# A change to a kernel

A Trainium2 kernel in raw Bass. Each change is traced through the code before it is run; then its result is given, and at the end why.

## The inputs

From the reference program:

~~~python
kernel_name = 'mk_decoder_preln_d1_seqx_r4_3ccc3a'
~~~

The reference program's inputs, by name, type and shape:

~~~text
x: float32 [16, 128, 1024]
ctx_4096: float32 [16, 128, 1024]
L0_attn_w_q_down: float32 [1024, 384]
L0_attn_w_q_up_nope: float32 [384, 4096]
L0_attn_w_q_up_rope: float32 [384, 2048]
L0_attn_w_kv_down: float32 [1024, 128]
L0_attn_w_k_rope: float32 [1024, 64]
L0_attn_w_uk: float32 [4096, 128]
L0_attn_w_uv: float32 [4096, 128]
L0_attn_w_out: float32 [4096, 1024]
L0_ffn_k0: bool [1024, 1024]
L0_ffn_s0: float32 []
L0_ffn_k1: bool [1024, 1024]
L0_ffn_s1: float32 []
L0_ffn_k2: bool [1024, 1024]
L0_ffn_s2: float32 []
~~~

## The kernel

This version passes the check below. Parts that the changes do not touch are left out, as marked.

~~~python
from contextlib import ExitStack
import numpy as np
import concourse.bass as bass
from concourse import mybir
F32 = mybir.dt.float32
F32R = mybir.dt.float32r
U8 = mybir.dt.uint8
I32 = mybir.dt.int32
ACT = mybir.ActivationFunctionType
ALU = mybir.AluOpType
AX_X = mybir.AxisListType.X
P = 128
BATCHES, SEQ, D = 16, 128, 1024
TOKENS = BATCHES * SEQ
KT = D // P
HEADS, QL, KVL, DN, DR, DV = 32, 384, 128, 128, 64, 128
QT = QL // P
HALF = DR // 2
QUAD = P // HALF
QUADS = HEADS // QUAD
PAIR = 2
CH = 512
CHUNKS = TOKENS // CH
BPC = CH // SEQ
# ... lines 25 to 28 left out
SCORE_SCALE = float(1.0 / np.sqrt(np.float32(DN + DR)))
MASKED = -1e30
HEAD_W = QL + KVL + KVL + D
# ... lines 32 to 36 left out
def as_f32(ap):
    return ap.bitcast(F32)
# ... lines 39 to 42 left out
def decoder(nc, a, scratch, out_d):
    x, w_down, w_heads, w_rope, context, signs, consts = (
        a["x"], a["w_down"], a["w_heads"], a["w_rope"], a["context"], a["signs"], a)
    tok_d, wabs_d, wvo_d, wqr_d, parts_d, x1_d, x2_d = scratch
    STEPS, UNITS, ROPES = 8, 4, CPG
    LAYERS, HID = 3, 2 * KT
# ... lines 49 to 67 stand in the diff
    USES_PREPARED, USES_OPENING, USES_FULL, USES_SWITCH, USES_LATER = 8, 10, 24, 14, 12
    ctx = ExitStack()
    with ctx:
        TABLES, HOME, ALL = 0, 2688, 212832
# ... lines 72 to 75 left out
        def home(offset, name, shape, dt=F32):
            return at(HOME + offset, name, shape, dt)
        ident, mask, cos, sin, k_tab = (at(TABLES + 512 * i, name, [P, SEQ]) for i, name in enumerate(
# ... lines 79 to 82 left out
        eps, power = limits[:, 0:1], limits[:, 4:8]
# ... lines 84 to 102 left out
        proj_hi = home(198656, "ab_proj_hi", [P, CH], F32R)
        ring_low = [home(200928 + 4 * ITEM_B * i, f"ab_low{i}", [P, ITEM_B], F32R) for i in range(2)]
# ... lines 105 to 111 stand in the diff
        hT_lo = home(188416, "pj_hT_lo", [P, SLICES, CH], F32R)
        k_rot = home(194560, "pj_k_rot", [DR, CH])
        k_sin = home(196608, "pj_k_sin", [DR, CH])
# ... lines 115 to 121 stand in the diff
        cr_qT = [home(o, f"cr_qT{i}", [P, KT, P]) for i, o in enumerate((20480, 24576))]
        cr_probs = [home(198656 + 512 * i, f"cr_probs{i}", [P, SEQ]) for i in range(2)]
# ... lines 124 to 126 left out
        cr_var, cr_rstd, cr_shift, cr_nmax, cr_total, cr_rtotal = (
            home(65728 + 64 * i, f"cr_{n}", [P, BATCHES]) for i, n in enumerate(
                ("var", "rstd", "shift", "nmax", "total", "rtotal")))
# ... lines 130 to 142 left out
        ff_var, ff_rstd, scale, scale2 = (home(209344 + 32 * i, f"ff_{n}", [P, BPC]) for i, n in enumerate(
# ... lines 144 to 147 left out
        def sem(name):
            return ctx.enter_context(nc.semaphore(name))
        qbank = [bank(f"at_qbank{i}") for i in range(2)]
# ... lines 151 to 155 left out
        prep_turned = outb[1]
        cr_turned, cr_out = qbank, [turned, value]
# ... lines 158 to 168 stand in the diff
        kv_raw_ready, kt_hi = sem("pj_kv_raw_ready"), sem("pj_kt_hi")
        kr_hi, kr_lo = sem("pj_kr_hi"), sem("pj_kr_lo")
# ... lines 171 to 194 left out
        cr_hn_ready, cr_turn_ready, cr_turn_taken, cr_score_ready, cr_max_ready, cr_exp_ready, cr_rtotal_ready = (
            sem(f"cr_{n}") for n in ("hn_ready", "turn_ready", "turn_taken", "score_ready", "max_ready", "exp_ready",
# ... lines 197 to 199 left out
        x2_out = [sem(f"cr_x2_out{c}") for c in range(CHUNKS)]
# ... lines 201 to 204 left out
        ff_x_in = [sem(f"ff_x_in{c}") for c in range(CHUNKS)]
        y_out = [sem(f"ff_y_out{c}") for c in range(CHUNKS)]
# ... lines 207 to 225 left out
        AHEAD, ITEMS = 5, 6
        CUT = {0: 0, 5: 1, 6: 2, 7: 3}
# ... lines 228 to 233 stand in the diff
        TILES_IN_CROSS = {8: 0, 9: 1, 10: 2, 11: 3}
        NORMS = list(NORMS_IN_LAST.values()) + list(NORMS_IN_CROSS.values())
        norm_at = {b: n for n, b in enumerate(NORMS)}
# ... lines 237 to 270 left out
        def _(sp):
            def load_pair(q, pair, i):
                sp.dma_start(ring[i][:, 0:2 * ITEM_A].rearrange("p (h n) -> p h n", h=2),
                             w_heads[q][:, 2 * pair:2 * pair + 2, 0:ITEM_A]).then_inc(ring_in[i], 16)
            def load_head(q, h, i):
                sp.dma_start(ring[i][:], w_heads[q][:, h, ITEM_A:HEAD_W]).then_inc(ring_in[i], 16)
            def load_raw_rope(q):
                sp.dma_start(wqr_raw, w_rope[q]).then_inc(wqr_raw_in, 16)
            def relayout(m, c):
                sp.wait_ge(rope_lo, 2 * (ROPES * m + c + 1))
                sp.dma_start(parts_d[c], as_f32(rope_parts[:])).then_inc(parts_out[c], 16)
                sp.wait_ge(parts_out[c], 16 * (m + 1))
                of = parts_d[c].rearrange("(h p) j n -> j p h n", h=QUAD)
                for j in range(4):
                    sp.dma_start(as_f32(qrope[c][j * HALF:(j + 1) * HALF]), of[j]).then_inc(qrope_in[c], 16)
            def load_tokens(c, lo, hi, done):
                sp.dma_start(as_f32(tok[:, c, lo:hi]), tok_d[c][:, lo:hi]).then_inc(done[c], 16)
            def load_x(g, c):
                sp.dma_start(acc[:, BPC * c:BPC * (c + 1), :], x_chunks[CPG * g + c]).then_inc(acc_in[c], 16)
            def store_x1(g, c):
                sp.dma_start(x1_chunks[c], acc[:, BPC * c:BPC * (c + 1), :]).then_inc(x1_out[c], 16)
            def store_wabs(q, p, uses):
                sp.wait_ge(q_taken, uses)
                sp.dma_start(wabs_d[q][:, p], as_f32(wabs[p][:]).rearrange("p a n -> p (a n)")).then_inc(wabs_out[p], 16)
            def store_wvo(q, p, uses):
                sp.wait_ge(q_taken, uses)
                sp.dma_start(wvo_d[q][:, p], as_f32(wvo[p][:]).rearrange("p a n -> p (a n)")).then_inc(wvo_out[p], 16)
            def store_wqr(q):
                sp.wait_ge(wqr_lo, q + 1)
                sp.dma_start(wqr_d[q], as_f32(wqr[:]).rearrange("p a n -> p (a n)")).then_inc(wqr_out, 16)
            def load_wabs(q, p):
                sp.dma_start(as_f32(wabs[p][:]).rearrange("p a n -> p (a n)"), wabs_d[q][:, p]).then_inc(wabs_in[p], 16)
            def load_wvo(q, p):
                sp.dma_start(as_f32(wvo[p][:]).rearrange("p a n -> p (a n)"), wvo_d[q][:, p]).then_inc(wvo_in[p], 16)
# ... lines 305 to 368 stand in the diff
                relayout(0, 1)
            def full_quad(q):
                parts, uses = 2 * (AHEAD + ITEMS * q), first_use(q)
                sp.wait_ge(ab_mm, parts)
                load_pair(q + 1, 0, 0)
# ... lines 374 to 457 left out
            def load_context(b):
                sp.dma_start(cr_ctx[b % 4][:], context[b]).then_inc(cr_ctx_in[b % 4], 16)
# ... lines 460 to 473 left out
            for to, of in ((sign_mul[:], consts["sign_mul"]), (sign_add[:], consts["sign_add"]),
                           (scale[:, 0:LAYERS], a["scales"])):
                sp.dma_start(to, of).then_inc(ff_const_in, 16)
# ... lines 477 to 508 left out
            c = CHUNKS - 1
            for t in range(BPC):
                for n in range(2):
                    cols = slice(n * CH, (n + 1) * CH)
                    sp.wait_ge(ff_summed, 2 * (BPC * c + t) + n + 1)
                    sp.dma_start(out_chunks[c][:, t, cols], ff_x[c % 2][:, t, cols]).then_inc(y_out[c], 16)
            sp.wait_ge(y_out[CHUNKS - 2], 16)
# ... lines 516 to 536 stand in the diff
            def project(i, m, k):
# ... lines 538 to 552 stand in the diff
                        pe.wait_ge(q_taken, taken + h)
                    at = h * ITEM_A
                    for k in range(QT):
                        ins = pe.matmul(qbank[(use + h) % 2][:, k * P:(k + 1) * P],
# ... lines 557 to 564 left out
            def absorb_half(m, s, n, i, use, taken):
                pe.wait_ge(w_lo_done, cuts(m, s, n))
# ... lines 567 to 617 left out
            def values(m, s, group):
                _, c = place(s)
# ... lines 620 to 629 left out
            def output(m, s, bl):
                pair, _ = place(s)
                for n in range(2):
                    pe.wait_ge(added, 4 * (STEPS * m + s) + 2 * bl + n + 1)
                    for h in range(PAIR):
                        at = slice((bl * PAIR + h) * SEQ, (bl * PAIR + h + 1) * SEQ)
                        cols = slice(h * D + n * CH, h * D + (n + 1) * CH)
                        ins = three_passes(pe, outb[n][:], val_hi[s % 2][:, at], val_lo[s % 2][:, at],
                                           wvo[pair][:, 0, cols], wvo[pair][:, 1, cols],
                                           h == 0, h == PAIR - 1)
# ... lines 640 to 662 stand in the diff
                                absorb_head(n, 4 + 2 * n, 3 + 2 * n)
                            elif what == "rope":
# ... lines 665 to 668 left out
            def opening():
                first = USES_PREPARED
                turn_kv(N - 1)
                pe.wait_ge(down_taken, 5 * (N - 1) + QT)
# ... lines 673 to 677 left out
                pe.wait_ge(down_taken, 5 * N)
                turn(0, 0)
                latent(1, 1, first + 7, first + 6)
                values(0, 0, 0)
# ... lines 682 to 688 stand in the diff
                if s + 1 < end:
                    turn(m, s + 1)
# ... lines 691 to 693 left out
                pair, _ = place(s)
# ... lines 695 to 723 left out
                if part:
                    what, _, _, at = part
# ... lines 726 to 751 left out
            def cross_probs(b):
# ... lines 753 to 755 left out
                pe.transpose(cr_pT, cr_probs[b % 2][:], ident[:]).then_inc(cr_pT_ready, 1)
# ... lines 757 to 790 left out
            def feed_hidden(c, layer):
                of = (c + layer) % 2
# ... lines 793 to 810 left out
            def feed_output(c, t):
                rows = slice(t * P, (t + 1) * P)
# ... lines 813 to 844 left out
        @block.scalar
# ... lines 846 to 863 stand in the diff
                               ACT.Copy).then_inc(cq_hi, 1)
            def keys(i):
                act.wait_ge(down_ready, 5 * i + 4)
                act.activation(kv_raw[:], down[3], ACT.Copy).then_inc(kv_raw_ready, 1)
                if i >= CPG:
                    act.wait_ge(key_out[i % CPG], 16)
                act.activation(tok[:, i % CPG, KT_HI:KT_HI + CH], down[3], ACT.Copy,
                               scale=SCORE_SCALE).then_inc(kt_hi, 1)
            def rope_keys(i):
                act.wait_ge(rot_ready, i + 1)
                act.activation(tok[0:DR, i % CPG, KR_HI:KR_HI + CH], k_rot[:], ACT.Copy)
                act.activation(tok[DR:P, i % CPG, KR_HI:KR_HI + CH], k_rot[:], ACT.Copy).then_inc(kr_hi, 1)
            def kv_values(i):
                act.wait_ge(prep_turn_ready, turn_at["kv", i] + 1)
                act.activation(tok[:, i % CPG, KV_HI:KV_HI + CH], prep_turned[:], ACT.Copy).then_inc(prep_turn_hi, 1)
            def take_pair(p, use, part):
                for h in range(2):
                    act.wait_ge(ab_mm, part + h + 1)
                    act.activation(wabs[p][:, 0, h * QL:(h + 1) * QL], qbank[(use + h) % 2][:, 0:QL],
                                   ACT.Copy).then_inc(ab_hi, 1)
            def take_head(h, use, part):
                for n in range(2):
                    at = h % 2 * D + n * CH
                    act.wait_ge(ab_mm, part + n + 1)
                    act.activation(wvo[h // 2][:, 0, at:at + CH], qbank[(use + n) % 2][:], ACT.Copy).then_inc(ab_hi, 1)
            def cut_half(n, i, part):
# ... lines 890 to 892 left out
                act.activation(proj_hi[:], ring[i][:, DV + n * CH:DV + (n + 1) * CH], ACT.Copy).then_inc(w_hi_done, 1)
            def latent(m, u, h, use):
                act.wait_ge(ql_mm, PAIR * (UNITS * m + u) + h + 1)
                act.activation(qlat[u % 2][:, 0, h, :], qbank[use % 2][:], ACT.Copy).then_inc(ql_hi, 1)
            def rope(m, c, moved):
# ... lines 898 to 900 left out
                for half in range(2):
                    act.wait_ge(rope_sum, 2 * at + half + 1)
                    act.activation(rope_parts[:, half, :], rope_tmp[:, 2 * half, :], ACT.Copy).then_inc(rope_hi, 1)
            def exps(m, s):
                i = s % 2
                act.wait_ge(max_ready, STEPS * m + s + 1)
                for j in range(PARTS):
                    ins = act.activation(probs[i][:, j, :], probs[i][:, j, :], ACT.Exp,
                                         bias=nmax[i][:, j:j + 1], accum_out=sums[i][:, j:j + 1])
                ins.then_inc(exp_ready, 1)
            def turn(m, s):
                act.wait_ge(turn_ready, STEPS * m + s + 1)
                act.activation(pT_hi[:], turned[:], ACT.Copy).then_inc(pT_hi_done, 1)
            def values(m, s):
                act.wait_ge(value_ready, STEPS * m + s + 1)
# ... lines 916 to 944 stand in the diff
                            act.wait_ge(wqr_raw_in, 16)
                            act.activation(wqr[:, 0], wqr_raw, ACT.Copy).then_inc(wqr_hi, 1)
                        if beside := BESIDE.get((i, k)):
# ... lines 948 to 950 left out
                            elif what == "B":
# ... lines 952 to 974 left out
            def slot(m, s, end, kind, first):
# ... lines 976 to 1006 left out
                if s == 0 and kind == "full":
                    act.wait_ge(wqr_raw_in, 16 * (m + 2))
                    act.wait_ge(wqr_out, 16 * (m + 2))
                    act.activation(wqr[:, 0], wqr_raw, ACT.Copy).then_inc(wqr_hi, 1)
            def cross_normalise(b):
# ... lines 1012 to 1014 left out
                act.activation(cr_hn[b % 2][:], x1_of(b), ACT.Identity, bias=cr_shift[:, b:b + 1],
                               scale=cr_rstd[:, b:b + 1]).then_inc(cr_hn_ready, 1)
# ... lines 1017 to 1048 left out
            def signs_to_weights(l, k):
# ... lines 1050 to 1055 left out
                ins = act.activation(ff_w[l][:, k, :], ff_bits[l][:, k, :], ACT.Identity, bias=sign_add[:, k:k + 1],
                                     scale=sign_mul[:, k:k + 1])
                if k == KT // 2 - 1:
                    ins.then_inc(w_by_act[l], 1)
            def feed_hidden(c, layer):
                to = (c + layer + 1) % 2
                for m in range(KT):
# ... lines 1063 to 1066 left out
                    act.activation(hid[:, m % 2, :], ff_lin[m % 2][:], ACT.Relu,
                                   scale=scale2[:, layer:layer + 1]).then_inc(relu_done, 1)
                    act.wait_ge(relu_done, count + 1)
                    act.activation(act_hi[to][m // 4][:, m % 4, :], hid[:, m % 2, :], ACT.Copy).then_inc(hid_hi, 1)
# ... lines 1071 to 1093 left out
        def _(pool):
            def cut_w_down(j):
                rows = PIECES[j]
                pool.wait_ge(w_hi_done, j + 1)
                pool.tensor_tensor(w_lo[:, rows, :], w_raw[:, rows, :], as_f32(w_hi[:, rows, :]),
                                   ALU.subtract).then_inc(w_lo_done, 1)
            def rope_key_sum(i):
                pool.wait_ge(down_taken, 5 * i + 5)
                pool.tensor_tensor(k_rot[:], k_rot[:], k_sin[:], ALU.add).then_inc(rot_ready, 1)
            def rope_keys_low(i):
                c = i % CPG
                pool.wait_ge(kr_hi, i + 1)
                pool.tensor_tensor(tok[0:DR, c, KR_LO:KR_LO + CH], k_rot[:],
                                   as_f32(tok[0:DR, c, KR_HI:KR_HI + CH]), ALU.subtract).then_inc(kr_lo, 1)
            def cut_half(m, s, n, i):
# ... lines 1109 to 1113 left out
                pool.tensor_tensor(low[:, cols], ring[i][:, cols], as_f32(proj_hi[:]), ALU.subtract).then_inc(w_lo_done, 1)
            def cut_rope(m):
                pool.wait_ge(wqr_hi, m + 1)
                pool.tensor_tensor(wqr[:, 1], wqr_raw, as_f32(wqr[:, 0]), ALU.subtract).then_inc(wqr_lo, 1)
            def normalise(m, s):
                i = s % 2
                pool.wait_ge(rsum_ready, STEPS * m + s + 1)
                pool.tensor_tensor(probs[i][:], probs[i][:], rsum[i].unsqueeze(2).to_broadcast([P, PARTS, SEQ]),
                                   ALU.mult).then_inc(probs_ready, 1)
            def rope_sums(taken):
                pool.wait_ge(q_taken, taken)
                for half, op in ((0, ALU.subtract), (1, ALU.add)):
                    pool.tensor_tensor(rope_tmp[:, 2 * half, :], rope_tmp[:, 2 * half, :],
                                       rope_tmp[:, 2 * half + 1, :], op).then_inc(rope_sum, 1)
            def rope_low(m, c):
                at = ROPES * m + c
                for half in range(2):
# ... lines 1131 to 1142 stand in the diff
                normalise(0, 0)
                rope_keys_low(N - 1)
                normalise(0, 1)
                rope_sums(first + 7)
                rope_low(0, 1)
            def slot(m, s, end, kind, first):
                finish = s - 1 in ROPE_AT and end > STEPS
                part = absorbed(kind, s)
                heads = part is not None and part[0] == "B"
# ... lines 1152 to 1157 left out
                if s + 2 < end:
                    normalise(m, s + 2)
                if finish:
                    rope_low(m + 1, ROPE_AT[s - 1])
                if s == 0 and kind == "full":
                    cut_rope(m + 1)
            for c in range(CPG):
# ... lines 1165 to 1172 stand in the diff
                                   ALU.pow).then_inc(cr_rstd_done, 1)
            def feed_root(c):
                pool.wait_ge(ff_var_done, c + 1)
                pool.tensor_tensor(ff_rstd[:], ff_var[:], power, ALU.pow).then_inc(ff_rstd_done, 1)
            def plain_signs(k):
                return pool.tensor_scalar(ff_w[0][:, k, :], ff_bits[0][:, k, :], 2.0, -1.0, ALU.mult, ALU.add)
# ... lines 1179 to 1215 left out
            feed()
        @block.vector
# ... lines 1218 to 1225 stand in the diff
            def moments(i, t):
                for h in range(2):
                    half_moments(i, t, h)
                whole_moments(i, t)
            def inverse(i, t):
# ... lines 1231 to 1248 stand in the diff
                dve.wait_ge(cq_hi, QT * i + m + 1)
                dve.tensor_tensor(tok[:, c, CQ_LO + m * CH:CQ_LO + (m + 1) * CH], down[m],
                                  as_f32(tok[:, c, CQ_HI + m * CH:CQ_HI + (m + 1) * CH]),
                                  ALU.subtract).then_inc(down_taken, 1)
            def keys(i):
                c = i % CPG
                dve.wait_ge(kt_hi, i + 1)
                dve.scalar_tensor_tensor(out=tok[:, c, KT_LO:KT_LO + CH], in0=down[3], scalar=SCORE_SCALE,
                                         in1=as_f32(tok[:, c, KT_HI:KT_HI + CH]), op0=ALU.mult,
                                         op1=ALU.subtract).then_inc(down_taken, 1)
            def rope_keys(i):
                of = down[4]
                def times_table(out, rows):
                    return dve.tensor_tensor(
                        out.rearrange("p (b s) -> p b s", b=BPC), of[rows, :].rearrange("p (b s) -> p b s", b=BPC),
                        k_tab[rows, :].unsqueeze(1).to_broadcast([DR, BPC, SEQ]), ALU.mult)
                dve.wait_ge(down_ready, 5 * i + 5)
                if i:
                    dve.wait_ge(kr_lo, i)
                times_table(k_rot[:], slice(0, DR))
# ... lines 1269 to 1275 stand in the diff
                for h in range(2):
                    cols = slice(h * QL, (h + 1) * QL)
                    dve.wait_ge(ab_hi, part + h + 1)
                    dve.tensor_tensor(wabs[p][:, 1, cols], qbank[(use + h) % 2][:, 0:QL], as_f32(wabs[p][:, 0, cols]),
                                      ALU.subtract).then_inc(q_taken, 1)
            def take_head(h, use, part):
                for n in range(2):
                    cols = slice(h % 2 * D + n * CH, h % 2 * D + (n + 1) * CH)
                    dve.wait_ge(ab_hi, part + n + 1)
                    dve.tensor_tensor(wvo[h // 2][:, 1, cols], qbank[(use + n) % 2][:], as_f32(wvo[h // 2][:, 0, cols]),
                                      ALU.subtract).then_inc(q_taken, 1)
            def latent(m, u, h, use):
                dve.wait_ge(ql_hi, PAIR * (UNITS * m + u) + h + 1)
                dve.tensor_tensor(qlat[u % 2][:, 1, h, :], qbank[use % 2][:], as_f32(qlat[u % 2][:, 0, h, :]),
                                  ALU.subtract).then_inc(q_taken, 1)
            def rope_half(m, c, half, use):
# ... lines 1292 to 1297 left out
                times(2 + half, (sin, cos)[half]).then_inc(q_taken, 1)
# ... lines 1299 to 1316 left out
            def turn(m, s):
                dve.wait_ge(pT_hi_done, STEPS * m + s + 1)
                dve.tensor_tensor(pT_lo[:], turned[:], as_f32(pT_hi[:]), ALU.subtract).then_inc(pT_lo_done, 1)
            def values(m, s):
                dve.wait_ge(val_hi_done, STEPS * m + s + 1)
                dve.tensor_tensor(val_lo[s % 2][:], value[:], as_f32(val_hi[s % 2][:]),
                                  ALU.subtract).then_inc(val_lo_done, 1)
            def add(m, s, bl, n, g):
                _, c = place(s)
# ... lines 1326 to 1330 left out
            def preparation():
                dve.memset(eps[:], EPS).then_inc(eps_set, 1)
# ... lines 1333 to 1358 stand in the diff
                                take_pair(n, 2 * n, 2 * n)
                            elif what == "B":
                                take_head(n, 4 + 2 * n, 4 + 2 * n)
                            elif what == "rope":
# ... lines 1363 to 1385 left out
            def slot(m, s, end, kind, first):
# ... lines 1387 to 1405 left out
                if part := absorbed(kind, s):
                    what, h, _, at = part
# ... lines 1408 to 1424 left out
            def cross_shift(b):
                dve.wait_ge(cr_rstd_done, norm_at[b] + 1)
                dve.scalar_tensor_tensor(out=cr_shift[:, b:b + 1], in0=cr_mv[:, b, 0:1], scalar=-1.0,
                                         in1=cr_rstd[:, b:b + 1], op0=ALU.mult, op1=ALU.mult).then_inc(cr_shift_done, 1)
# ... lines 1429 to 1496 left out
            def feed_hidden(c, layer):
                to = (c + layer + 1) % 2
# ... lines 1499 to 1506 left out
            def feed():
                for c in range(CHUNKS):
# ... lines 1509 to 1512 left out
                    for t in range(BPC):
                        for n in range(2):
                            at = ff_x[c % 2][:, t, n * CH:(n + 1) * CH]
                            dve.wait_ge(ff_out_ready, 2 * BPC * c + 2 * t + n + 1)
                            dve.scalar_tensor_tensor(out=at, in0=ff_out[n][:], scalar=scale[:, 2:3], in1=at,
                                                     op0=ALU.mult, op1=ALU.add).then_inc(ff_summed, 1)
# ... lines 1519 to 1541 left out
def constants():
# ... lines 1543 to 1548 left out
    cos, sin = np.cos(angle).astype(np.float32), np.sin(angle).astype(np.float32)
# ... lines 1550 to 1552 left out
    return {
        "ident": np.eye(P, dtype=np.float32),
        "mask": np.where(np.tril(np.ones((SEQ, SEQ), bool)), 0, MASKED).astype(np.float32),
        "cos": np.tile(cos, (QUAD, 1)),
        "sin": np.tile(sin, (QUAD, 1)),
# ... lines 1558 to 1561 left out
def kernel(x, ctx_4096, L0_attn_w_q_down, L0_attn_w_q_up_nope, L0_attn_w_q_up_rope, L0_attn_w_kv_down,
# ... lines 1563 to 1568 left out
    w_down = np.concatenate([np.asarray(L0_attn_w_q_down), np.asarray(L0_attn_w_kv_down), wkr,
                             wkr[:, HALF:], wkr[:, :HALF]], axis=1)
    w_down = w_down.reshape(KT, P, 5 * P).transpose(1, 0, 2)
    nope_t = np.asarray(L0_attn_w_q_up_nope).reshape(QL, HEADS, DN).transpose(1, 2, 0)
    heads = np.concatenate([nope_t, np.asarray(L0_attn_w_uk).reshape(HEADS, DN, KVL),
                            np.asarray(L0_attn_w_uv).reshape(HEADS, DV, KVL),
                            np.asarray(L0_attn_w_out).reshape(HEADS, DV, D)], axis=2)
    heads = heads.reshape(QUADS, QUAD, P, HEAD_W).transpose(0, 2, 1, 3)
    w_rope = np.asarray(L0_attn_w_q_up_rope).reshape(QT, P, QUADS, QUAD, 2, HALF).transpose(2, 1, 0, 4, 3, 5)
    w_rope = w_rope.reshape(QUADS, P, QT, 2, P)
    ctx_t = ctx_4096.reshape(BATCHES, SEQ, KT, P).transpose(0, 3, 2, 1).reshape(BATCHES, P, KT * SEQ)
    context = np.concatenate([ctx_4096, ctx_t], axis=2)
# ... lines 1581 to 1587 stand in the diff
    a = {name: nc.dram_tensor(f"in_{name}", v.shape, mybir.dt.from_np(v.dtype), kind="ExternalInput").ap()
         for name, v in arrays.items()}
    out = nc.dram_tensor("out", [TOKENS, D], F32, kind="ExternalOutput").ap()
    build(nc, a, out)
    r = run_bass_kernel_spmd(nc, [{f"in_{name}": v for name, v in arrays.items()}], core_ids=[0])
    return r.results[0]["out"].reshape(BATCHES, SEQ, D)
~~~

## The check

Each version is built for the chip and then run in the instruction-level simulator with its race detector on. The run must end, and the outputs must be finite and agree with the reference within bounds. A version can fail by a data race, a semaphore race, a deadlock, NaN or inf, wrong values, a read of memory that it has not written, or a refusal by the build. The simulator fills memory that was never written with NaN and refuses most reads of bytes that still belong to an earlier tile. The race detector takes semaphore waits and drains, with what follows from them, as order. Queue order serves between TensorE's matmuls and transposes, except in the row-tile case below; on another engine it does not order a compute instruction's write after an earlier compute instruction's read, whatever the distance. It also counts as data races, when nothing orders them, two engines on one PSUM bank and 32-partition quadrant, reads included; two matmuls from different row tiles of one tiling mode into one bank and quadrant; and two Pool instructions in which different Q7 cores both read or both write the same 16 partitions, the cores being counted from each operand's start partition. A wait on an engine's compute instruction covers its earlier compute instructions. Most reads of SBUF or PSUM bytes last written under another tensor's name are refused, padding included.

## Change 1, to the kernel above

~~~diff
--- before.py
+++ after.py
@@ -49,19 +49,27 @@
     PARTS = 2 * PAIR
     WC = 5 * P
     SLICES = 3
-    PIECES = (slice(0, 1), slice(1, 2), slice(2, 4), slice(4, KT))
+    LOADS = (slice(0, 1), slice(1, 2), slice(2, 4), slice(4, KT))
+    PIECES = (slice(0, 1), slice(1, 2), slice(2, 4), slice(4, 6), slice(6, KT))
     UK, ITEM_A, ITEM_B = QL, QL + KVL, DV + D
     ORDER = (2, 3, 0, 1)
     N = len(ORDER)
     ROPE_AT = {1: 0, 4: 1}
-    turns = [("x", 0), ("x", 1)]
+    turns, highs = [("m", 0), ("r", 0)], [("m", 0), ("x", 0), ("r", 0), ("x", 1)]
     for g in range(KT * N):
         if g + 2 < KT * N:
-            turns.append(("x", g + 2))
+            highs.append(("x", g + 2))
         if g % KT == 2 and g > KT:
             turns.append(("kv", g // KT - 1))
+            highs.append(("kv", g // KT - 1))
+        if g % KT == 5 and g < KT * (N - 1):
+            turns += [("m", g // KT + 1), ("r", g // KT + 1)]
+            highs += [("m", g // KT + 1), ("r", g // KT + 1)]
     turns.append(("kv", N - 1))
+    highs.append(("kv", N - 1))
     turn_at = {of: z for z, of in enumerate(turns)}
+    hi_at = {of: z for z, of in enumerate(highs)}
+    lo_at = {of: z for z, of in enumerate(of for of in highs if of[0] in ("x", "kv"))}
     BESIDE = {(0, 4): ("A", 0), (0, 6): ("A", 1), (1, 4): ("B", 0), (1, 6): ("B", 1),
               (3, 2): ("rope", 0), (3, 4): ("latent", 0), (3, 6): ("latent", 1)}
     WQR_W, WABS_W, WVO_W = QT * 2 * P, PAIR * QL, PAIR * D
@@ -105,7 +113,9 @@
         wvo, qlat, qrope = [wvo0, wvo1], [qlat0, qlat1], [qrope0, qrope1]
         wqr_raw = rope_tmp[:].rearrange("p a n -> p (a n)")[:, 0:WQR_W]
         w_raw = home(67584, "pj_w_raw", [P, KT, WC])
-        xt = [home(92160, "pj_x0", [P, BPC, D]), home(124928, "pj_x1", [P, BPC, D])]
+        xn, xt = home(92160, "pj_xn", [P, BPC, D]), home(124928, "pj_xt", [P, KT, CH])
+        means = [home(o, f"pj_means{i}", [P, CH]) for i, o in enumerate((88064, 83968))]
+        rdevs = [home(o, f"pj_rdevs{i}", [P, CH]) for i, o in enumerate((90112, 86016))]
         w_hi = home(141312, "pj_w_hi", [P, KT, WC], F32R)
         w_lo = home(161792, "pj_w_lo", [P, KT, WC], F32R)
         hT_hi = home(182272, "pj_hT_hi", [P, SLICES, CH], F32R)
@@ -115,7 +125,7 @@
         kv_raw = home(198656, "pj_kv_raw", [P, CH])
         stats = home(200704, "pj_stats", [P, 2, 2, 6])
         mv = home(200800, "pj_mv", [P, BPC, 2])
-        std, rstd, shift = (home(200832 + 32 * i, f"pj_{n}", [P, BPC]) for i, n in enumerate(("std", "rstd", "shift")))
+        std, rstd, unused = (home(200832 + 32 * i, f"pj_{n}", [P, BPC]) for i, n in enumerate(("std", "rstd", "unused")))
         cr_x = [home(o, f"cr_x{i}", [P, D]) for i, o in enumerate((61440, 0, 4096, 8192, 83968, 88064))]
         cr_ctx = [home(o, f"cr_ctx{i}", [P, 2 * D]) for i, o in enumerate((75776, 92160, 200928, 67584))]
         cr_hn = [home(o, f"cr_hn{i}", [P, D]) for i, o in enumerate((12288, 16384))]
@@ -158,11 +168,11 @@
         cr_score, cr_pT = score[:, 0, 0], score[:, 2, 0]
         ff_turned, ff_lin, ff_out = outb, qbank, [turned, value]
         ident_in, const_in, w_hi_done, w_lo_done = sem("pj_ident_in"), sem("pj_const_in"), sem("pj_w_hi_done"), sem("pj_w_lo_done")
-        x_in = [[sem(f"pj_x_in{i}_{t}") for t in range(BPC)] for i in range(2)]
-        w_in = [sem(f"pj_w_in{j}") for j in range(len(PIECES))]
+        x_in, xt_in = ([sem(f"pj_{n}{t}") for t in range(BPC)] for n in ("x_in", "xt_in"))
+        w_in = [sem(f"pj_w_in{j}") for j in range(len(LOADS))]
         zeroed, eps_set = sem("pj_zeroed"), sem("pj_eps_set")
-        var_ready, std_ready, rstd_done, shift_ready, first_hn_ready, hn_ready = (
-            sem(f"pj_{n}") for n in ("var_ready", "std_ready", "rstd_done", "shift_ready", "first_hn_ready", "hn_ready"))
+        var_ready, std_ready, rstd_done, centred, hn_ready, tile_used = (
+            sem(f"pj_{n}") for n in ("var_ready", "std_ready", "rstd_done", "centred", "hn_ready", "tile_used"))
         prep_turn_ready, prep_turn_hi, prep_turn_taken = (
             sem(f"pj_{n}") for n in ("turn_ready", "turn_hi", "turn_taken"))
         down_ready, down_taken, cq_hi = sem("pj_down_ready"), sem("pj_down_taken"), sem("pj_cq_hi")
@@ -228,6 +238,7 @@
         def cuts(m, s, n):
             return len(PIECES) + 2 * (QUAD * m + CUT[s]) + n + 1
         x_chunks = x.rearrange("(c b p) d -> c p b d", c=CHUNKS, p=P)
+        x_turned = a["x_turned"]
         x1_chunks = x1_d.rearrange("(c b p) d -> c p b d", c=CPG, p=P)
         NORMS_IN_LAST = {0: 0, 1: 1, 2: 2, 3: 3, 6: 4, 7: 5}
         NORMS_IN_CROSS = {0: 8, 1: 9, 2: 6, 3: 7, 4: 10, 5: 11, 6: 12, 7: 13, 8: 14, 9: 15}
@@ -305,64 +316,88 @@
             def load_wqr(q):
                 sp.dma_start(as_f32(wqr[:]).rearrange("p a n -> p (a n)"), wqr_d[q]).then_inc(wqr_in, 16)
             def load_x_tile(i, t):
-                sp.dma_start(xt[i % 2][:, t, :], x_chunks[ORDER[i]][:, t, :]).then_inc(x_in[i % 2][t], 16)
+                if i:
+                    sp.wait_ge(var_ready, BPC * (i - 1) + t + 1)
+                sp.dma_start(xn[:, t, :], x_chunks[ORDER[i]][:, t, :]).then_inc(x_in[t], 16)
+            def load_turned(i, j):
+                if i:
+                    sp.wait_ge(prep_turn_taken, lo_at["x", KT * (i - 1) + 2 * j + 1] + 1)
+                tiles = slice(2 * j, 2 * j + 2)
+                sp.dma_start(xt[:, tiles, :], x_turned[ORDER[i]][:, tiles, :]).then_inc(xt_in[j], 16)
             def load_w_down(j):
-                rows = PIECES[j]
+                rows = LOADS[j]
                 sp.dma_start(w_raw[:, rows, :], w_down[:, rows, :]).then_inc(w_in[j], 16)
             def preparation():
                 for t in range(BPC):
                     load_x_tile(0, t)
+                sp.dma_start(ident[:], consts["ident"]).then_inc(ident_in, 16)
+                load_turned(0, 0)
                 load_w_down(0)
-                sp.dma_start(ident[:], consts["ident"]).then_inc(ident_in, 16)
+                load_turned(0, 1)
                 load_w_down(1)
                 load_w_down(2)
                 load_w_down(3)
+                load_x_tile(1, 0)
+                load_turned(0, 2)
+                load_x_tile(1, 1)
+                load_x_tile(1, 2)
+                load_pair(0, 0, 0)
+                load_turned(0, 3)
+                load_x_tile(1, 3)
+                load_pair(0, 1, 1)
+                for to, name in ((k_tab, "k_tab"), (mask, "mask"), (cos, "cos"), (sin, "sin")):
+                    sp.dma_start(to[:], consts[name]).then_inc(const_in, 16)
                 for p in range(2):
                     sp.sem_inc(wabs_out[p], 16)
                     sp.sem_inc(wvo_out[p], 16)
                 sp.sem_inc(wqr_out, 16)
-                load_pair(0, 0, 0)
-                load_pair(0, 1, 1)
-                for t in range(BPC):
-                    load_x_tile(1, t)
-                for to, name in ((k_tab, "k_tab"), (mask, "mask"), (cos, "cos"), (sin, "sin")):
-                    sp.dma_start(to[:], consts[name]).then_inc(const_in, 16)
                 def store_queries(i):
                     sp.wait_ge(down_taken, 5 * i + QT)
                     sp.dma_start(tok_d[i][:, 0:KT_HI], as_f32(tok[:, i, 0:KT_HI])).then_inc(cq_out[i], 16)
                 def store_keys(i):
                     sp.wait_ge(zeroed, 1)
                     sp.wait_ge(kr_lo, i + 1)
-                    sp.wait_ge(prep_turn_taken, turn_at["kv", i] + 1)
+                    sp.wait_ge(prep_turn_taken, lo_at["kv", i] + 1)
                     sp.dma_start(tok_d[i][:, KT_HI:PACK], as_f32(tok[:, i, KT_HI:PACK])).then_inc(key_out[i], 16)
-                def x_free(i):
-                    sp.wait_ge(prep_turn_ready, turn_at["x", KT * i + KT - 1] + 1)
+                load_turned(1, 0)
+                load_x_tile(2, 0)
+                load_turned(1, 1)
+                for t in range(1, BPC):
+                    load_x_tile(2, t)
+                load_turned(1, 2)
                 sp.wait_ge(ab_mm, 2)
                 load_head(0, 0, 0)
-                x_free(0)
-                for t in range(BPC):
-                    load_x_tile(2, t)
                 store_wabs(0, 0, 2)
+                load_turned(1, 3)
                 sp.wait_ge(ab_mm, 4)
                 load_head(0, 1, 1)
                 store_wabs(0, 1, 4)
+                load_turned(2, 0)
                 store_queries(0)
+                load_x_tile(3, 0)
+                load_turned(2, 1)
+                load_x_tile(3, 1)
                 store_keys(0)
+                load_x_tile(3, 2)
+                load_turned(2, 2)
+                load_x_tile(3, 3)
                 sp.wait_ge(ab_mm, 6)
                 load_head(0, 2, 0)
-                x_free(1)
-                for t in range(BPC):
-                    load_x_tile(3, t)
+                load_turned(2, 3)
                 sp.wait_ge(ab_mm, 8)
                 load_head(0, 3, 1)
                 store_wvo(0, 0, 8)
+                load_turned(3, 0)
                 store_queries(1)
+                load_turned(3, 1)
                 store_keys(1)
-                x_free(2)
+                load_turned(3, 2)
+                sp.wait_ge(var_ready, BPC * N)
                 load_raw_rope(0)
+                load_turned(3, 3)
                 store_wqr(0)
                 relayout(0, 0)
-                x_free(3)
+                sp.wait_ge(prep_turn_taken, lo_at["x", KT * N - 1] + 1)
                 load_x(0, 0)
                 sp.wait_ge(down_ready, 5 * N)
                 load_x(0, 1)
@@ -516,21 +551,38 @@
             sp.wait_ge(y_out[CHUNKS - 1], 16 * 2 * BPC)
         @block.tensor
         def _(pe):
-            def turn_x(s):
-                i, k = s // KT, s % KT
-                z = turn_at["x", s]
-                if i == 0:
-                    pe.wait_ge(first_hn_ready, BPC)
+            def spread(to, i, t, of):
+                return pe.transpose(to[:, t * P:(t + 1) * P], of.to_broadcast([P, P]), ident[:])
+            def spread_first():
+                for t in range(BPC):
+                    pe.wait_ge(var_ready, t + 1)
+                    m = spread(prep_turned, 0, t, mv[:, t, 0:1])
+                    if t == BPC - 1:
+                        m.then_inc(prep_turn_ready, 1)
+                    pe.wait_ge(rstd_done, t + 1)
+                    r = spread(qbank[0], 0, t, rstd[:, t:t + 1])
+                r.then_inc(prep_turn_ready, 1)
+            def spread_means(i):
+                pe.wait_ge(var_ready, BPC * (i + 1))
+                if i == 1:
+                    pe.wait_ge(prep_turn_hi, hi_at["m", 0] + 1)
                 else:
-                    pe.wait_ge(hn_ready, BPC * i)
-                if z:
-                    pe.wait_ge(prep_turn_taken, z)
+                    pe.wait_ge(prep_turn_taken, lo_at["kv", i - 2] + 1)
                 for t in range(BPC):
-                    ins = pe.transpose(prep_turned[:, t * P:(t + 1) * P], xt[i % 2][:, t, k * P:(k + 1) * P], ident[:])
+                    ins = spread(prep_turned, i, t, mv[:, t, 0:1])
+                ins.then_inc(prep_turn_ready, 1)
+            def spread_rdevs(i):
+                pe.wait_ge(rstd_done, BPC * (i + 1))
+                pe.wait_ge(prep_turn_hi, hi_at["m", i] + 1)
+                for t in range(BPC):
+                    ins = spread(prep_turned, i, t, rstd[:, t:t + 1])
                 ins.then_inc(prep_turn_ready, 1)
             def turn_kv(i):
                 pe.wait_ge(kv_raw_ready, i + 1)
-                pe.wait_ge(prep_turn_taken, turn_at["kv", i])
+                if i + 1 < N:
+                    pe.wait_ge(prep_turn_hi, hi_at["r", i + 1] + 1)
+                else:
+                    pe.wait_ge(prep_turn_taken, lo_at["kv", i - 1] + 1)
                 for b in range(BPC):
                     ins = pe.transpose(prep_turned[:, b * P:(b + 1) * P], kv_raw[:, b * P:(b + 1) * P], ident[:])
                 ins.then_inc(prep_turn_ready, 1)
@@ -538,15 +590,17 @@
                 s = KT * i + k
                 if k == 0 and i:
                     pe.wait_ge(down_taken, 5 * (i - 1) + m + 1)
-                if m == 0 and (s == 0 or s + 2 >= KT * N):
-                    pe.wait_ge(prep_turn_taken, turn_at["x", s] + 1)
-                if i == 0 and m == 0 and k in (0, 1, 2, 4):
-                    pe.wait_ge(w_lo_done, (0, 1, 2, 4).index(k) + 1)
+                if m == 0:
+                    pe.wait_ge(prep_turn_taken, lo_at["x", s] + 1)
+                if i == 0 and m == 0 and k in (0, 1, 2, 4, 6):
+                    pe.wait_ge(w_lo_done, (0, 1, 2, 4, 6).index(k) + 1)
                 cols = slice(m * P, (m + 1) * P)
                 ins = three_passes(pe, down[m], w_hi[:, k, cols], w_lo[:, k, cols],
                                    hT_hi[:, s % SLICES, :], hT_lo[:, s % SLICES, :], k == 0, k == KT - 1)
                 if k == KT - 1:
                     ins.then_inc(down_ready, 1)
+                elif m == 4:
+                    ins.then_inc(tile_used, 1)
             def absorb_pair(i, use, taken):
                 for h in range(2):
                     if not (isinstance(taken, int) and taken + h <= 0):
@@ -640,23 +694,25 @@
                     ins.then_inc(out_ready, 1)
             def preparation():
                 pe.wait_ge(ident_in, 16)
-                turn_x(0)
+                spread_first()
                 first = USES_PREPARED
                 for i in range(N):
                     for k in range(KT):
-                        s = KT * i + k
-                        if s and s + 2 < KT * N:
-                            turn_x(s + 2)
                         for m in range(5):
                             project(i, m, k)
-                            if s == 0 and m in (0, 2):
-                                turn_x(m // 2 + 1)
                             if m == 2 and k == 2 and i:
                                 turn_kv(i - 1)
+                            if k == 5 and i + 1 < N:
+                                if m == 0:
+                                    spread_means(i + 1)
+                                elif m == 3:
+                                    spread_rdevs(i + 1)
                         if beside := BESIDE.get((i, k)):
                             what, n = beside
                             if what == "A":
                                 pe.wait_ge(ring_in[n], 16)
+                                if n == 0:
+                                    pe.wait_ge(prep_turn_hi, hi_at["r", 0] + 1)
                                 absorb_pair(n, 2 * n, 2 * n - 1)
                             elif what == "B":
                                 pe.wait_ge(ring_in[n], 32)
@@ -682,7 +738,7 @@
                 pe.wait_ge(ring_in[0], 48)
                 absorb_head(0, first + 8, first + 7)
                 pe.wait_ge(kr_lo, N)
-                pe.wait_ge(prep_turn_taken, turn_at["kv", N - 1] + 1)
+                pe.wait_ge(prep_turn_taken, lo_at["kv", N - 1] + 1)
                 pe.wait_ge(val_lo_done, 1)
             def slot(m, s, end, kind, first):
                 use = USE[kind]
@@ -846,18 +902,26 @@
         def _(act):
             def cut_w_down(j):
                 rows = PIECES[j]
-                act.wait_ge(w_in[j], 16)
+                act.wait_ge(w_in[min(j, len(LOADS) - 1)], 16)
                 act.activation(w_hi[:, rows, :], w_raw[:, rows, :], ACT.Copy).then_inc(w_hi_done, 1)
             def root(i, t):
                 act.wait_ge(var_ready, BPC * i + t + 1)
                 act.activation(std[:, t:t + 1], mv[:, t, 1:2], ACT.Sqrt, bias=eps[:, 0:1]).then_inc(std_ready, 1)
-            def first_normalise(t):
-                act.wait_ge(shift_ready, t + 1)
-                act.activation(xt[0][:, t, :], xt[0][:, t, :], ACT.Identity, bias=shift[:, t:t + 1],
-                               scale=rstd[:, t:t + 1]).then_inc(first_hn_ready, 1)
-            def turn_x(s):
-                act.wait_ge(prep_turn_ready, turn_at["x", s] + 1)
-                act.activation(hT_hi[:, s % SLICES, :], prep_turned[:], ACT.Copy).then_inc(prep_turn_hi, 1)
+            def take_spread(of, i):
+                act.wait_ge(prep_turn_ready, turn_at[of, i] + 1)
+                if i == 1:
+                    act.wait_ge(w_lo_done, len(PIECES))
+                act.activation((means if of == "m" else rdevs)[i % 2][:], (qbank[0] if (of, i) == ("r", 0) else prep_turned)[:],
+                               ACT.Copy).then_inc(prep_turn_hi, 1)
+            def cut_x(s):
+                act.wait_ge(hn_ready, s + 1)
+                if s >= SLICES:
+                    i, k = (s - SLICES) // KT, (s - SLICES) % KT
+                    if k == KT - 1:
+                        act.wait_ge(down_ready, 5 * (i + 1))
+                    else:
+                        act.wait_ge(tile_used, (KT - 1) * i + k + 1)
+                act.activation(hT_hi[:, s % SLICES, :], xt[:, s % KT, :], ACT.Copy).then_inc(prep_turn_hi, 1)
             def query(i, m):
                 act.wait_ge(down_ready, 5 * i + m + 1)
                 act.activation(tok[:, i % CPG, CQ_HI + m * CH:CQ_HI + (m + 1) * CH], down[m],
@@ -916,29 +980,32 @@
                 act.activation(val_hi[s % 2][:], value[:], ACT.Copy).then_inc(val_hi_done, 1)
             def preparation():
                 act.wait_ge(eps_set, 1)
-                act.activation(shift[:, 3:4], eps[:], ACT.Sqrt)
-                root(0, 0)
+                act.activation(unused[:, 0:1], eps[:], ACT.Sqrt)
                 for t in range(BPC):
-                    first_normalise(t)
-                    if t + 1 < BPC:
-                        root(0, t + 1)
-                    if t == 1:
-                        cut_w_down(0)
+                    root(0, t)
+                take_spread("m", 0)
+                cut_w_down(0)
+                cut_x(0)
+                take_spread("r", 0)
                 cut_w_down(1)
-                turn_x(0)
+                cut_x(1)
                 cut_w_down(2)
-                turn_x(1)
-                cut_w_down(3)
                 first = USES_PREPARED
                 for i in range(N):
                     for k in range(KT):
                         s = KT * i + k + 2
                         if s < KT * N:
-                            turn_x(s)
+                            cut_x(s)
+                        if (i, k) == (0, 1):
+                            cut_w_down(3)
+                            cut_w_down(4)
                         if k == 0 and i:
                             rope_keys(i - 1)
                         if k == 2 and i:
                             kv_values(i - 1)
+                        if k == 5 and i + 1 < N:
+                            take_spread("m", i + 1)
+                            take_spread("r", i + 1)
                         if k < BPC and i < N - 1:
                             root(i + 1, k)
                         if (i, k) == (N - 1, 0):
@@ -1131,12 +1198,25 @@
                     pool.wait_ge(rope_hi, 2 * at + half + 1)
                     pool.tensor_tensor(rope_parts[:, 2 + half, :], rope_tmp[:, 2 * half, :],
                                        as_f32(rope_parts[:, half, :]), ALU.subtract).then_inc(rope_lo, 1)
+            def scale_x(s):
+                if s % KT == 0 or s == 1:
+                    pool.wait_ge(prep_turn_hi, hi_at["r", s // KT] + 1)
+                pool.wait_ge(centred, s + 1)
+                of = xt[:, s % KT, :]
+                pool.tensor_tensor(of, of, rdevs[s // KT % 2][:], ALU.mult).then_inc(hn_ready, 1)
             def opening():
                 first = USES_PREPARED
-                for i in range(N - 1):
-                    rope_key_sum(i)
-                    rope_keys_low(i)
-                cut_rope(0)
+                cut_w_down(0)
+                for s in range(1, KT * N):
+                    scale_x(s)
+                    if s < len(PIECES):
+                        cut_w_down(s)
+                    if s >= KT and s % KT == 3:
+                        rope_key_sum(s // KT - 1)
+                    if s >= KT and s % KT == 4:
+                        rope_keys_low(s // KT - 1)
+                    if s == KT * (N - 1) + 5:
+                        cut_rope(0)
                 rope_sums(first + 2)
                 rope_low(0, 0)
                 rope_key_sum(N - 1)
@@ -1165,8 +1245,6 @@
                 ins = pool.memset(as_f32(tok[DR:P, c, KR_LO:KR_LO + CH]), 0.0)
             ins.then_inc(zeroed, 1)
             pool.wait_ge(zeroed, 1)
-            for j in range(len(PIECES)):
-                cut_w_down(j)
             def cross_root(b):
                 pool.wait_ge(cr_var_done, norm_at[b] + 1)
                 pool.tensor_tensor(cr_rstd[:, b:b + 1], cr_var[:, b:b + 1], power[:, 0:1],
@@ -1218,8 +1296,8 @@
         def _(dve):
             def half_moments(i, t, h):
                 if h == 0:
-                    dve.wait_ge(x_in[i % 2][t], 16 * (i // 2 + 1))
-                dve.bn_stats(stats[:, t % 2, h, :], xt[i % 2][:, t, h * 512:(h + 1) * 512])
+                    dve.wait_ge(x_in[t], 16 * (i + 1))
+                dve.bn_stats(stats[:, t % 2, h, :], xn[:, t, h * 512:(h + 1) * 512])
             def whole_moments(i, t):
                 dve.drain()
                 dve.bn_aggr(mv[:, t, :], stats[:, t % 2].rearrange("p h s -> p (h s)")).then_inc(var_ready, 1)
@@ -1231,18 +1309,20 @@
                 e = BPC * i + t
                 dve.wait_ge(std_ready, e + 1)
                 dve.reciprocal(rstd[:, t:t + 1], std[:, t:t + 1]).then_inc(rstd_done, 1)
-                dve.wait_ge(rstd_done, e + 1)
-            def first_shift(t):
-                inverse(0, t)
-                dve.scalar_tensor_tensor(out=shift[:, t:t + 1], in0=mv[:, t, 0:1], scalar=-1.0, in1=rstd[:, t:t + 1],
-                                         op0=ALU.mult, op1=ALU.mult).then_inc(shift_ready, 1)
-            def normalise(i, t):
-                inverse(i, t)
-                of = xt[i % 2][:, t, :]
-                dve.tensor_scalar(of, of, mv[:, t, 0:1], rstd[:, t:t + 1], ALU.subtract, ALU.mult).then_inc(hn_ready, 1)
-            def turn_x(s):
-                dve.wait_ge(prep_turn_hi, turn_at["x", s] + 1)
-                dve.tensor_tensor(hT_lo[:, s % SLICES, :], prep_turned[:], as_f32(hT_hi[:, s % SLICES, :]),
+            def centre_x(s):
+                i, k = s // KT, s % KT
+                if k % 2 == 0:
+                    dve.wait_ge(xt_in[k // 2], 16 * (i + 1))
+                if k == 0:
+                    dve.wait_ge(prep_turn_hi, hi_at["m", i] + 1)
+                dve.tensor_tensor(xt[:, k, :], xt[:, k, :], means[i % 2][:], ALU.subtract).then_inc(centred, 1)
+            def scale_first():
+                dve.wait_ge(centred, 1)
+                dve.wait_ge(prep_turn_ready, turn_at["r", 0] + 1)
+                dve.tensor_tensor(xt[:, 0, :], xt[:, 0, :], qbank[0][:], ALU.mult).then_inc(hn_ready, 1)
+            def cut_x(s):
+                dve.wait_ge(prep_turn_hi, hi_at["x", s] + 1)
+                dve.tensor_tensor(hT_lo[:, s % SLICES, :], xt[:, s % KT, :], as_f32(hT_hi[:, s % SLICES, :]),
                                   ALU.subtract).then_inc(prep_turn_taken, 1)
             def query(i, m):
                 c = i % CPG
@@ -1269,7 +1349,7 @@
                 times_table(k_sin[:], slice(DR, P)).then_inc(down_taken, 1)
             def kv_values(i):
                 c = i % CPG
-                dve.wait_ge(prep_turn_hi, turn_at["kv", i] + 1)
+                dve.wait_ge(prep_turn_hi, hi_at["kv", i] + 1)
                 dve.tensor_tensor(tok[:, c, KV_LO:KV_LO + CH], prep_turned[:],
                                   as_f32(tok[:, c, KV_HI:KV_HI + CH]), ALU.subtract).then_inc(prep_turn_taken, 1)
             def take_pair(p, use, part):
@@ -1333,26 +1413,37 @@
                 moments(0, 0)
                 for t in range(1, BPC):
                     half_moments(0, t, 0)
-                    first_shift(t - 1)
+                    inverse(0, t - 1)
                     half_moments(0, t, 1)
                     whole_moments(0, t)
-                first_shift(BPC - 1)
-                turn_x(0)
-                turn_x(1)
-                dve.wait_ge(const_in, 16 * 4)
+                inverse(0, BPC - 1)
+                centre_x(0)
+                scale_first()
+                centre_x(1)
+                cut_x(0)
+                centre_x(2)
+                cut_x(1)
                 first = USES_PREPARED
                 for i in range(N):
                     for k in range(KT):
-                        s = KT * i + k + 2
-                        if s < KT * N:
-                            turn_x(s)
+                        s = KT * i + k
+                        if s + 2 < KT * N:
+                            cut_x(s + 2)
+                        if s + 3 < KT * N:
+                            centre_x(s + 3)
                         if k == 2 and i:
                             kv_values(i - 1)
                         if i < N - 1:
+                            if k == 0:
+                                dve.wait_ge(prep_turn_hi, hi_at["m", i] + 1)
                             if k < BPC:
                                 moments(i + 1, k)
+                            if k == 1:
+                                dve.wait_ge(prep_turn_hi, hi_at["r", i] + 1)
                             if 1 <= k <= BPC:
-                                normalise(i + 1, k - 1)
+                                inverse(i + 1, k - 1)
+                        if (i, k) == (0, KT - 2):
+                            dve.wait_ge(const_in, 16 * 4)
                         if beside := BESIDE.get((i, k)):
                             what, n = beside
                             if what == "A":
@@ -1581,7 +1672,8 @@
     signs = np.stack([np.asarray(k).reshape(KT, P, D).transpose(1, 0, 2)
                       for k in (L0_ffn_k0, L0_ffn_k1, L0_ffn_k2)]).view(np.int32)
     scales = np.broadcast_to(np.stack([np.asarray(s).reshape(()) for s in (L0_ffn_s0, L0_ffn_s1, L0_ffn_s2)]), (P, 3))
-    arrays = {"x": x.reshape(TOKENS, D), "w_down": w_down, "w_heads": heads, "w_rope": w_rope, "context": context,
+    x_turned = x.reshape(CHUNKS, CH, KT, P).transpose(0, 3, 2, 1)
+    arrays = {"x": x.reshape(TOKENS, D), "x_turned": x_turned, "w_down": w_down, "w_heads": heads, "w_rope": w_rope, "context": context,
               "signs": signs, "scales": scales, **constants()}
     arrays = {name: np.ascontiguousarray(v) for name, v in arrays.items()}
     nc = bacc.Bacc("TRN2", target_bir_lowering=False, num_devices=1)
~~~

### Trace

1. Hunks in order.
- Constants: `LOADS` (4), `PIECES` (5); `turns` (PE spreads and kv), `highs` (ACT copies), `hi_at`, `lo_at`.
- Buffers: `xt` pair becomes `xn` and `xt`; new `means`, `rdevs`; `shift` becomes `unused`.
- Semaphores: `x_in`, `xt_in`, `centred`, `tile_used`; `shift_ready` and `first_hn_ready` go.
- SP: loads of `x_turned`, reordered.
- PE: x transposes removed; `spread_*` into `prep_turned` or `qbank[0]`.
- ACT: `take_spread`, `cut_x`. Pool: `scale_x`, `cut_w_down`. DVE: `centre_x`, `scale_first`, `cut_x`.
- Host: `x_turned`.

2. Space. `xn` is 92160 to 108544 as [4,1024] fp32, 16384 bytes. If home offsets are bytes, it ends at 108544; `xt` at 124928 to 141312 meets `w_hi`. `w_raw` is 67584 + 8·640·4 = 88064. `means[0]` is 88064 to 90112, `rdevs[0]` to 92160: they fit. `means[1]` at 83968 to 86016 and `rdevs[1]` to 88064 lie inside `w_raw`, rows 6 and 7 (row 6 starts at 67584+15360=82944). They are first written for i=1, where `take_spread` waits `w_lo_done >= len(PIECES)` = 5. Pool's five cuts are the last reads of `w_raw`, and ACT's reads precede them through `w_hi_done`. A later read under `w_raw` does not occur. Closed by that wait.

3. Index lists. `turns`: m0, r0, then at g=5 m1, r1; g=10 kv0; g=13 m2, r2; g=18 kv1; g=21 m3, r3; g=26 kv2; then kv3. PE order: project (0,k=5) m=0 gives m1, m=3 gives r1; (1,2) gives kv0; (1,5) m2, r2. It matches. `highs`: m0, x0, r0, x1, x2 (g=0), up to x7 (g=5), m1, r1, x8 and so on; at g=10 x12 then kv0. ACT order: m0, x0, r0, x1, then per k `cut_x(s+2)`, kv at k=2, spreads at k=5. At g=10 ACT issues x12 and then `kv_values(0)`. It matches. `lo_at` keeps x and kv in that order; DVE does `cut_x(s+2)`, `centre_x(s+3)`, then kv at k=2: x12, kv0. It matches. The generator's inner `of` shadows harmlessly.

4. First trip. DVE moments t=0 raise `var_ready`. PE spreads mv[:,0,0:1] broadcast [P,P]; the transpose against identity yields rows holding the mean per token. Output[j,t] = mv[t]: right for `xt` as [feature, token]. A stride-0 operand on dim 1 leaves dim 0 alone. The scale spread for t goes to `qbank[0]`, after `rstd_done`. PE increments at 1 (m) and at 2 (r).
Is a bank conflict possible at m0? ACT waits `prep_turn_ready >= 1`, which comes after the t=3 mean; the r transposes then go to another bank. `scale_first` (DVE) and `take_spread("r",0)` (ACT) both read `qbank[0]`. Both wait for `prep_turn_ready` >= 2 (`turn_at["r",0]`=1). Are they ordered? ACT `take_spread("r",0)` follows ACT `cut_x(0)`, which waits `hn_ready >= 1`, incremented by `scale_first`. DVE's read therefore precedes ACT's. That closes it, and PE's `absorb_pair` with n=0 waits `hi_at["r",0]+1`.

5. `hn_ready` has two incrementers, DVE once for s=0 and Pool for s≥1. Can Pool's increment satisfy the wait for 1? Pool's `scale_x(1)` waits `prep_turn_hi >= hi_at["r",0]+1` = 3, which needs ACT's `cut_x(0)`, after `hn_ready` 1. Ordered; no ambiguity.
`w_hi_done` and `w_lo_done`: `cut_w_down(0..4)` run in order on ACT; later `cut_half` counts begin from len(PIECES)=5. Pool cuts 0, then after s=1..4 cuts 1..4; consistent with `cuts`.
`prep_turn_hi` and `prep_turn_taken` each have one engine.

6. Pool, ACT and DVE deadlock check. Pool: cut 0 (`w_hi_done` 1), scale 1 (needs r0 and `centred` 2), cut 1, scale 2, cut 2, scale 3, cut 3, scale 4, cut 4. ACT: m0, cut 0, x0, r0, cut 1, x1, cut 2, then loop k=0: x2; k=1: x3, then cuts 3 and 4; k=2: x4. ACT x3 waits `hn_ready` 4, from Pool scale 3, which needs Pool cut 2 (ACT cut 2 is earlier). x3 also waits `tile_used >= 1`, PE tile 0, m=4. ACT cut 3 then releases Pool cut 3; scale 4, cut 4. No cycle. PE tile 0 needs `w_lo_done` 1 and lo x0; tile 1 needs 2; tile 2 needs 3; tile 4 needs 4; tile 6 needs 5. ACT x4 waits for tile 1, fine.
DVE: centre 0, scale_first, centre 1, cut 0, centre 2, cut 1; loop k=0: cut 2, centre 3, moments(1,0).

7. Is `xt` slot reuse safe? `load_turned(i, j)` waits `prep_turn_taken` for x of 8(i-1)+2j+1; DVE's `cut_x` is the last reader, after ACT's read through `prep_turn_hi`. `centre_x(s)` in place waits `xt_in`. Within one increment, for i=1 j=0 the value is 32 after one load at 16; the next load is issued after a consumer. Is the earlier wait of 16 ordered before the second increment? `centre_x` of i precedes `cut_x`. Closed.
`xn[:,t]` reload waits `var_ready`, raised by `bn_aggr` after `dve.drain()`; stats reads are covered.

8. Does mv overwrite race with PE reads? Moments (i+1,k) rewrite mv. DVE at k=0 waits `prep_turn_hi >= hi_at["m",i]+1`: ACT copied the mean spread, so PE had read mv. ACT's `root` read of mv[:,t,1:2] for i: `inverse(i,t)` waited `std_ready`. Reciprocal into rstd: at k=1 waits r of i. Is `std` write by ACT root(i+1,k) after DVE's reciprocal read of std for i? ACT reached r of i, which follows PE's wait on `rstd_done >= 4(i+1)`... for i=0, root(1,0) follows `take_spread("r",0)`, which follows PE's rstd waits. Ordered.

9. PSUM `prep_turned`. `spread_means(1)` waits m0 copied. `spread_rdevs(i)` waits hi m_i. `turn_kv(i-1)` waits hi r_i. `spread_means(i≥2)` waits lo kv(i-2). `turn_kv(N-1)` waits lo kv(N-2). Closed.
PE at (0,5) m=0 waits `var_ready >= 8`: DVE moments(1,0..3) run at k=0..3, `rstd_done` 8 at k=4. DVE at k=4 did cut 6, centre 7; cut 6 needs ACT x6, needing tile 3 on PE. Fine. At k=5, m=3 on PE needs `rstd_done` 8 (inverse(1,3) at k=4). Fine.
ACT at k=5: x7, m1, r1. DVE at k=5: cut 7, `centre_x(8)`, which waits hi m1; ACT m1 needs PE at tile 5 m=0, needing lo x5. Fine. `xt_in[0]` 32 needs `load_turned(1,0)`: SP waits lo x1.

10. ACT x8 waits `hn_ready` 9; Pool scale 8 waits r1. For s=8, `s % KT == 0`. For scale s=11: `rope_key_sum(0)` waits `down_taken` 5, from DVE's tail of i=0; is it ahead of what Pool must supply? DVE's takes for i=0 follow its k loop and precede `centre_x(11)` only if the hidden tail sits there; Pool's scale 11 itself needs `centre_x(11)`, issued at (1,0) after `cut_x(10)`. ACT issues x10 before its `rope_keys(0)`, which waits `rot_ready` 1. So scale 11 runs, then the sum, then ACT `rope_keys(0)`. Scale 12 needs `cut_x(11)`, after ACT x11 at (1,1); `rope_keys_low(0)` then finds `kr_hi` 1. No cycle in the printed lines.

11. SP's blocking order: does any load stand behind a wait that needs it? `load_turned(1,3)` follows `ab_mm >= 2` (PE at (0,4)) and `q_taken` 2; it is needed by `centre_x(14)` at g=11. `load_turned(2,0)` follows `ab_mm >= 4` at (0,6); needed at g=13. `load_turned(2,2)` follows `store_keys(0)` (lo kv0 at g=10, and `rope_keys_low(0)`); needed by centre 20 at g=17. `load_turned(2,3)` follows `ab_mm` 6 (g=12) and lo x15 (g=13); needed at g=19. `load_turned(3,0)` follows `ab_mm` 8 (g=14); needed at g=21. `load_turned(3,2)` follows `store_keys(1)` (g=18); needed at g=25. `load_turned(3,3)` needs lo x23 (g=21); needed at g=27. No cycle.

12. End of Pool. `cut_rope(0)` follows scale 29. PE's rope at (3,2), g=26, would need `wqr_lo`; scale 29 needs `centre_x(29)`, issued by DVE at g=26 right after `cut_x(28)`, whose ACT copy waits only for `hn_ready` 29 and tile 25. ACT's `wqr_hi` copy at (3,0) has its raw load after `var_ready` 16 (g=19). Closed.
Next: `rope_sums(first + 2)` follows scale 31, which needs `cut_x(30)` at g=28. ACT's `rope` waits `rope_sum`; if ACT called it at g=26 or g=27, x30 would lie behind it and the engines would stop. ACT's call of `rope` is among the omitted lines 952 to 974, so this cannot be settled; calling it at g=28 or later is compatible.

13. Remaining data orders. `hT_hi` rewrite waits `tile_used` (seven per chunk, from k=0..6 at m=4) or `down_ready`; project waits lo x for every s, so DVE's reads are covered too. `rdevs[0]` is rewritten by r2 after ACT x15 waited `hn_ready` 16, covering all Pool reads of chunk 0; `means[0]` follows through `centred`. Stats reuse has a drain in between: slot 0 at t=2 is written before that t's own drain, but the drain of t=1 follows the aggregate of t=0. Closed.
`wqr_raw` loads now wait for `var_ready` rather than transposes; `xn` has no other reader. `load_x(0,0)` waits lo x31, the last `xt` read.

14. Values. `x_turned` is [chunk, feature in tile, tile, token], token b·128+p as in `x_chunks`, matching columns t·P+j of the spreads. (x−mean)·rstd is the same normalisation. GpSimd touches only SBUF: `rdevs`, `xt`, weights. The Trainium skill's PSUM page forbids it PSUM, and s=0, whose factor lies in `qbank[0]`, goes to DVE with one PSUM input, as that page allows.

15. Weighing. No printed line gives a fault. The riskiest new access is the shared `qbank[0]` read by DVE and ACT, closed by `act.wait_ge(hn_ready, s + 1)` before `take_spread("r", 0)`. The residual risk is a hang at Pool's late `rope_sums`, resting on unprinted ACT lines. The forecast is a pass.

Verdict before the run: it passes the check (chance of passing: 70 in 100).

### Result

The version passed the check. It also gave the right result on a Trainium2 chip.

## Why change 1 passed

A near version failed with a data race:

~~~text
PsumBankConflict: PSUM bank conflict (core 0): Activation READ(at_out1) and the earlier DVE READ(at_out1) both use PSUM bank 7, partitions 0-31, and nothing orders them: the earlier instruction is DVE instruction #18 and engine Activation is only synchronized with DVE instructions through #16.
Prior Instruction I-8410 : DVE TensorTensor wait:S[pj_turn_ready]>=1 out=[dt.float32@pj_xt_85_set:[[4096, 128], [1, 512]]] in=[dt.float32@pj_xt_85_set:[[4096, 128], [1, 512]], dt.float32@at_out1_set:[[512, 128], [1, 512]]] op=AluOpType.subtract  update:S[pj_centred]++1
[cut]
~~~

From that version to this one:

~~~diff
--- before.py
+++ after.py
@@ -1314,10 +1314,7 @@
                 if k % 2 == 0:
                     dve.wait_ge(xt_in[k // 2], 16 * (i + 1))
-                if s == 0:
-                    dve.wait_ge(prep_turn_ready, turn_at["m", 0] + 1)
-                elif k == 0 or s == 1:
+                if k == 0:
                     dve.wait_ge(prep_turn_hi, hi_at["m", i] + 1)
-                dve.tensor_tensor(xt[:, k, :], xt[:, k, :], (means[i % 2] if s else prep_turned)[:],
-                                  ALU.subtract).then_inc(centred, 1)
+                dve.tensor_tensor(xt[:, k, :], xt[:, k, :], means[i % 2][:], ALU.subtract).then_inc(centred, 1)
             def scale_first():
                 dve.wait_ge(centred, 1)
~~~

The rule comes from the check and the message: two engines reading one PSUM bank and quadrant need an order. The first spread of means in `prep_turned` is the weak point. In the near version `centre_x(0)` on DVE waited for `prep_turn_ready` 1 and read `prep_turned`; ACT's `take_spread("m", 0)` waits for the same count and reads the same bank. Both are released by PE's one increment, and nothing orders them. The message names the DVE subtract with `wait:S[pj_turn_ready]>=1` reading `at_out1`; ACT's instruction is cut, but the only ACT read of that bank before `cut_x(0)` waits for `hn_ready` is `take_spread("m", 0)`.

Here `centre_x` subtracts `means[i % 2][:]` for every s, and at k = 0 waits `prep_turn_hi` at `hi_at["m", i] + 1`, which is 1 for i = 0. ACT alone reads the mean spread, and DVE reads SBUF after that copy.

`qbank[0]` still has two readers, but ordered: `scale_first` raises `hn_ready`, ACT's `cut_x(0)` waits for 1, and `take_spread("r", 0)` follows it. Later `prep_turned` reads by DVE, in `kv_values`, wait for ACT's copy through `prep_turn_hi`. The Trainium skill's PSUM page says reads against reads collide on the chip too; no chip run of the near version is shown.

The trace in hindsight. The forecast was right. Step 4 did most of the work, ordering the two `qbank[0]` readers through `hn_ready`. For the mean spread it asked only about PE against ACT, and step 9's list for `prep_turned`, up to "Closed", likewise gave only PE's waits; neither said that `centre_x(0)` reads `means[0]` instead of `prep_turned`, which is the line the near version lacked. Step 12 left open whether ACT's omitted call of `rope` could hang against `rope_sums`; the run settles that it does not. Step 10 also leaned on DVE's unprinted tail, and the run settles that too.

To carry over. When a change spreads a per-token value into a PSUM bank and lets another engine copy it out, list every engine that reads that bank and find the semaphore ordering each pair of reads. A producer count that both readers wait for does not by itself order them with each other.
